# GRU with ternary-weight projection: start-up loads moved between queues, weight preparation spread over the first recurrence steps, and the projection's and first products' waits split by half

A Trainium2 kernel in raw Bass, reviewed for correctness before it was run.

## The reference

~~~python
import numpy as np
import jax
import jax.numpy as jnp
def _softmax(x, axis=-1):
    return jax.nn.softmax(x, axis=axis)
def _gelu(x):
    return jax.nn.gelu(x, approximate=True)
def _silu(x):
    return jax.nn.silu(x)
def _sigmoid(x):
    return jax.nn.sigmoid(x)
def _layernorm(x, axis=-1, eps=1e-05):
    m = jnp.mean(x, axis=axis, keepdims=True)
    v = jnp.var(x, axis=axis, keepdims=True)
    return (x - m) / jnp.sqrt(v + eps)
def _scatter_add(tgt, idx, src, axis=0):
    return tgt.at[idx].add(src)
def _segment_sum(src, seg, n):
    return jax.ops.segment_sum(src, seg, n)
kernel_name = 'mk_adaln_ffn_d1_seqx_r8_dcd929'
def setup_inputs(seed: int=0):
    np.random.seed(seed)
    _w = jnp.asarray
    def _rec_inputs():
        import jax
        import jax.numpy as jnp
        _rk = jax.random.key(seed)
        x = -1.394e-06 + 0.9999 * jax.random.normal(jax.random.fold_in(_rk, 1), (32, 32, 256), jnp.float32)
        _lenS = 32 - jax.random.randint(jax.random.fold_in(_rk, 7), (32,), 0, max(1, 32 // 4) + 1, jnp.int32)
        _lenS2 = 32 - jax.random.randint(jax.random.fold_in(_rk, 8), (32,), 0, max(1, 32 // 4) + 1, jnp.int32)
        cond_2048 = -0.00499425 + 1.0058 * jax.random.normal(jax.random.fold_in(_rk, 11), (32, 256), jnp.float32)
        return (x, cond_2048)
    x, cond_2048 = _rec_inputs()
    def _L0_cond_setup():
        import jax, jax.numpy as jnp
        import numpy as np
        B, T, D = (16, 128, 256)
        key = jax.random.key(seed)
        k0, k1, k2, k3 = jax.random.split(key, 4)
        scale = 1.0 / np.sqrt(D)
        return {'initial_state': jax.random.normal(k0, (B, D), jnp.float32), 'inputs': jax.random.normal(k1, (B, T, D), jnp.float32), 'W_ih': jax.random.normal(k2, (D, 3 * D), jnp.float32) * scale, 'W_hh': jax.random.normal(k3, (D, 3 * D), jnp.float32) * scale, 'b_ih': jnp.zeros((3 * D,), jnp.float32), 'b_hh': jnp.zeros((3 * D,), jnp.float32)}
    _L0_cond_all = _L0_cond_setup()
    _L0_cond_in = {k: v for k, v in _L0_cond_all.items() if k in ('W_ih', 'W_hh', 'b_ih', 'b_hh')}
    del _L0_cond_all
    def _L0_ffn_setup():
        import jax, jax.numpy as jnp
        import numpy as np
        B, S, D_IN, D_OUT = (4, 256, 256, 256)
        EPS = 1e-10
        key = jax.random.key(seed)
        kx, kw, kb = jax.random.split(key, 3)
        x = jax.random.normal(kx, (B, S, D_IN), dtype=jnp.float32)
        weight = jax.random.normal(kw, (D_OUT, D_IN), dtype=jnp.float32) * 0.02
        bias = jax.random.normal(kb, (D_OUT,), dtype=jnp.float32) * 0.02
        return {'x': x, 'weight': weight, 'bias': bias}
    _L0_ffn_all = _L0_ffn_setup()
    _L0_ffn_in = {k: v for k, v in _L0_ffn_all.items() if k in ('weight', 'bias')}
    del _L0_ffn_all
    return {'x': x, 'cond_2048': cond_2048, 'L0_cond_W_ih': _L0_cond_in['W_ih'], 'L0_cond_W_hh': _L0_cond_in['W_hh'], 'L0_cond_b_ih': _L0_cond_in['b_ih'], 'L0_cond_b_hh': _L0_cond_in['b_hh'], 'L0_ffn_weight': _L0_ffn_in['weight'], 'L0_ffn_bias': _L0_ffn_in['bias']}
def reference(x, cond_2048, L0_cond_W_ih, L0_cond_W_hh, L0_cond_b_ih, L0_cond_b_hh, L0_ffn_weight, L0_ffn_bias):
    import jax
    import jax.numpy as jnp
    def _L0_cond_ref(initial_state, inputs, W_ih, W_hh, b_ih, b_hh):
        import jax, jax.numpy as jnp
        import numpy as np
        B, T, D = (16, 128, 256)
        def cell(h, x):
            gi = x @ W_ih + b_ih
            gh = h @ W_hh + b_hh
            i_r, i_z, i_n = jnp.split(gi, 3, axis=-1)
            h_r, h_z, h_n = jnp.split(gh, 3, axis=-1)
            r = jax.nn.sigmoid(i_r + h_r)
            z = jax.nn.sigmoid(i_z + h_z)
            n = jnp.tanh(i_n + r * h_n)
            h_new = (1.0 - z) * n + z * h
            return (h_new, h_new)
        xs = jnp.swapaxes(inputs, 0, 1)
        _, hs = jax.lax.scan(cell, initial_state, xs)
        return jnp.swapaxes(hs, 0, 1)
    def _L0_ffn_ref(x, weight, bias):
        import jax, jax.numpy as jnp
        import numpy as np
        B, S, D_IN, D_OUT = (4, 256, 256, 256)
        EPS = 1e-10
        scale = jnp.mean(jnp.abs(weight))
        w_t = jnp.clip(jnp.round(weight / (scale + EPS)), -1.0, 1.0)
        w_ste = weight + jax.lax.stop_gradient(w_t * scale - weight)
        return jnp.einsum('bsi,oi->bso', x, w_ste) + bias
    x = x + _L0_ffn_ref(_L0_cond_ref(cond_2048, x, L0_cond_W_ih, L0_cond_W_hh, L0_cond_b_ih, L0_cond_b_hh), L0_ffn_weight, L0_ffn_bias)
    return x
_drawn_inputs = setup_inputs
def setup_inputs(seed=0):
    import zlib
    import numpy as np
    out = dict(_drawn_inputs(seed))
    spreads = {'L0_cond_b_ih': (0.0, 0.558), 'L0_cond_b_hh': (0.0, 0.8)}
    factors = {'L0_ffn_bias': 2.782}
    for name, (base, spread) in spreads.items():
        noise = np.random.default_rng([zlib.crc32(name.encode()), seed]).standard_normal(out[name].shape)
        drawn = base * np.exp(spread * noise) if base else spread * noise
        out[name] = jnp.asarray(drawn.astype(out[name].dtype))
    for name, factor in factors.items():
        out[name] = (out[name] * factor).astype(out[name].dtype)
    return out
~~~

## The kernel before

This version passed the check below.

~~~python
from contextlib import ExitStack
import concourse.bass as bass
from concourse import mybir
F32 = mybir.dt.float32
ALU = mybir.AluOpType
ACT = mybir.ActivationFunctionType
P = 128
B, T, D = 32, 32, 256
BLOCKS = P // B
BW = D // BLOCKS
HALVES = 2
HW = BW // HALVES
GATES = 3
GROUP = BLOCKS
GROUPS = T // GROUP
RING = 2 * GROUP
LOOPS = T // RING - 2
EPS = 1e-10
WARM_UP = 6, 0
def gru_projection_kernel(nc, xT, x_rows, h0, w_ih, w_hh, gate_biases, w_out, b_out, y_rows):
    with ExitStack() as ctx:
        def sb(name, shape):
            return ctx.enter_context(nc.sbuf_tensor(name, shape, F32))
        def pb(name, width):
            return ctx.enter_context(nc.psum_tensor(name, [P, 512], F32))[:, 0:width]
        def sem(name):
            return ctx.enter_context(nc.semaphore(name))
        wi = sb("wi", [P, HALVES, BLOCKS, GATES * BW])
        wh = sb("wh", [P, HALVES, BLOCKS, GATES * BW])
        wt = sb("wt", [P, HALVES, D])
        w_pos = sb("w_pos", [P, HALVES, D])
        w_neg = sb("w_neg", [P, HALVES, D])
        w_abs = sb("w_abs", [P, HALVES, D])
        x_in = sb("x_in", [P, RING, HALVES, B])
        x_res = sb("x_res", [P, 2, D])
        y = sb("y", [P, 2, D])
        h_init = sb("h_init", [P, 2, BW])
        factors = sb("factors", [P, BW, 2])
        addends = sb("addends", [P, BW, 2])
        states = sb("states", [P, BW, 2])
        hT = sb("hT", [P, HALVES, RING, B])
        biases = sb("biases", [P, 6, BW])
        gate_bias = sb("gate_bias", [P, GATES, BW])
        inputs = sb("inputs", [P, 2, 4, BW])
        out_bias = sb("out_bias", [P, D])
        zeros = sb("zeros", [P, D])
        ones = sb("ones", [P, P])
        r = sb("r", [P, BW])
        z = sb("z", [P, BW])
        rhn = sb("rhn", [P, BW])
        n_pre = sb("n_pre", [P, BW])
        abs_sum = sb("abs_sum", [P, 1])
        scale = sb("scale", [P, 1])
        above = sb("above", [P, 1])
        below = sb("below", [P, 1])
        minus_scale = sb("minus_scale", [P, 1])
        table = sb("table", [P, 1])
        ps_rh = [pb(f"ps_rh{i}", 2 * BW) for i in range(2)]
        ps_z = [pb(f"ps_z{i}", BW) for i in range(2)]
        ps_in = pb("ps_in", GATES * BW)
        ps_y = [pb(f"ps_y{i}", D) for i in range(2)]
        ps_sum = pb("ps_sum", 1)
        s_x = [sem(f"s_x{i}") for i in range(2)]
        s_res = [sem(f"s_res{i}") for i in range(2)]
        s_wi = sem("s_wi")
        s_wh = sem("s_wh")
        s_wo = sem("s_wo")
        s_h0 = sem("s_h0")
        s_bias = sem("s_bias")
        s_obias = sem("s_obias")
        s_stored = sem("s_stored")
        s_const = sem("s_const")
        s_flags = sem("s_flags")
        s_gbias = sem("s_gbias")
        s_gi = sem("s_gi")
        s_inputs = sem("s_inputs")
        s_seedz = sem("s_seedz")
        s_seedrh = sem("s_seedrh")
        s_yseed = sem("s_yseed")
        s_rh = sem("s_rh")
        s_zp = sem("s_zp")
        s_r = sem("s_r")
        s_z = sem("s_z")
        s_u = sem("s_u")
        s_n = sem("s_n")
        s_rhn = sem("s_rhn")
        s_npre = sem("s_npre")
        s_zh = sem("s_zh")
        s_h = sem("s_h")
        s_hT = sem("s_hT")
        s_yp = sem("s_yp")
        s_y = sem("s_y")
        s_wt = sem("s_wt")
        s_abs = sem("s_abs")
        s_sum = sem("s_sum")
        block = ctx.enter_context(nc.Block())
        def known_below(t, bound):
            return isinstance(t, int) and t < bound
        @block.sync
        def _(sp):
            def load_x(g, slot):
                sp.dma_start(x_in[:, slot * GROUP:(slot + 1) * GROUP, :, :].rearrange("p t c b -> p (t c b)"),
                             xT[:, bass.ds(g * GROUP * BW, GROUP * BW)]).then_inc(s_x[slot], 16)
            def load_residual(g, slot):
                sp.dma_start(x_res[:, slot, :], x_rows[bass.ds(g * P, P), :]).then_inc(s_res[slot], 16)
            def store(g, slot):
                sp.dma_start(y_rows[bass.ds(g * P, P), :], y[:, slot, :]).then_inc(s_stored, 16)
            load_x(0, 0)
            for c in range(HALVES):
                sp.dma_start(wi[:, c].rearrange("p j n -> p (j n)"), w_ih[:, c, :]).then_inc(s_wi, 16)
            for c in range(HALVES):
                sp.dma_start(wh[:, c].rearrange("p j n -> p (j n)"), w_hh[:, c, :]).then_inc(s_wh, 16)
            load_x(1, 1)
            def period(g, slot, first=False, last=False):
                if not first:
                    sp.wait_ge(s_y, g - 1)
                    store(g - 2, slot)
                if not last:
                    sp.wait_ge(s_gi, (g + 1) * GROUP)
                    load_x(g + 2, slot)
                if not first:
                    sp.wait_ge(s_stored, 16 * (g - 1))
                load_residual(g, slot)
            for g in range(2):
                period(g, g, first=True)
            with sp.Fori(1, GROUPS // 2 - 1) as i:
                for slot in range(2):
                    period(2 * i + slot, slot)
            for g in range(GROUPS - 2, GROUPS):
                period(g, g % 2, last=True)
            for g in range(GROUPS - 2, GROUPS):
                sp.wait_ge(s_y, g + 1)
                store(g, g % 2)
            sp.wait_ge(s_stored, 16 * GROUPS)
        @block.gpsimd
        def _(pool):
            pool.dma_start(wt[:, :, :], w_out).then_inc(s_wo, 16)
            pool.dma_start(out_bias[:, :], b_out.to_broadcast([P, D])).then_inc(s_obias, 16)
        @block.scalar
        def _(act):
            act.dma_start(biases[:, :, :].rearrange("p g e -> p (g e)"),
                          gate_biases.to_broadcast([BLOCKS, B, 6 * BW])).then_inc(s_bias, 16)
            act.dma_start(h_init[:, :, :], h0).then_inc(s_h0, 16)
            act.wait_ge(s_const, 1)
            act.activation(table[:, :], zeros[:, 0:1], ACT.Sigmoid)
            def seed_z(s):
                act.activation(ps_z[s % 2], inputs[:, s % 2, 2, :], ACT.Copy).then_inc(s_seedz, 1)
            def seed_rh(s):
                act.activation(ps_rh[s % 2], inputs[:, s % 2, 0:2, :].rearrange("p g e -> p (g e)"),
                               ACT.Copy).then_inc(s_seedrh, 1)
            def seed_y(slot):
                act.activation(ps_y[slot], out_bias[:, :], ACT.Copy).then_inc(s_yseed, 1)
            def step(t, s):
                seeds = not (isinstance(t, int) and t == T - 1)
                if s % GROUP == 0 and not known_below(t, GROUP):
                    if known_below(t, RING):
                        act.wait_ge(s_obias, 16)
                    seed_y((s // GROUP + 1) % 2)
                if seeds:
                    act.wait_ge(s_inputs, t + 2)
                    if not known_below(t, 1):
                        act.wait_ge(s_u, t)
                    seed_z(s + 1)
                act.wait_ge(s_rh, t + 1)
                act.activation(r[:, :], ps_rh[s % 2][:, BW:2 * BW], ACT.Sigmoid).then_inc(s_r, 1)
                if seeds:
                    seed_rh(s + 1)
                act.wait_ge(s_zp, t + 1)
                act.activation(z[:, :], ps_z[s % 2], ACT.Sigmoid).then_inc(s_z, 1)
                act.activation(factors[:, :, 1], ps_z[s % 2], ACT.Sigmoid, scale=-1.0).then_inc(s_u, 1)
                for c in range(HALVES):
                    act.wait_ge(s_npre, HALVES * t + c + 1)
                    act.activation(addends[:, c * HW:(c + 1) * HW, 0], n_pre[:, c * HW:(c + 1) * HW],
                                   ACT.Tanh).then_inc(s_n, 1)
            act.wait_ge(s_wo, 16)
            act.activation(w_abs[:, :, :], wt[:, :, :], ACT.Abs, accum_out=abs_sum[:, :]).then_inc(s_abs, 1)
            act.wait_ge(s_flags, 1)
            act.wait_ge(s_inputs, 1)
            seed_z(0)
            seed_rh(0)
            for t in range(RING):
                step(t, t)
            with act.Fori(1, LOOPS + 1) as i:
                for k in range(RING):
                    step(RING * i + k, k)
            for t in range(T - RING, T):
                step(t, t % RING)
            seed_y((GROUPS - 1) % 2)
        @block.tensor
        def _(pe):
            def tiles(bank, stationary, w, c0, c1, start=False, stop=True, seeded=True):
                for j in range(BLOCKS):
                    done = pe.matmul(bank[j * B:(j + 1) * B, :], stationary, w[:, j, c0:c1],
                                     start=start, stop=stop, tile_position=(0, j * B), skip_group_check=seeded)
                return done
            def input_product(t, s, rounds):
                if s % GROUP == 0:
                    pe.wait_ge(s_x[s // GROUP % 2], 16 * (rounds + 1))
                if not known_below(t, 1):
                    pe.wait_ge(s_inputs, t)
                for c in range(HALVES):
                    done = tiles(ps_in, x_in[:, s % RING, c, :], wi[:, c], 0, GATES * BW,
                                 start=c == 0, stop=c == 1, seeded=False)
                done.then_inc(s_gi, 1)
            def hidden_product(t, s):
                for c in range(HALVES):
                    pe.wait_ge(s_hT, HALVES * t + c + 1)
                    if c == 0:
                        pe.wait_ge(s_seedrh, t + 1)
                    done = tiles(ps_rh[s % 2], hT[:, c, s % RING, :], wh[:, c], 0, 2 * BW)
                done.then_inc(s_rh, 1)
                pe.wait_ge(s_seedz, t + 1)
                for c in range(HALVES):
                    done = tiles(ps_z[s % 2], hT[:, c, s % RING, :], wh[:, c], 2 * BW, 3 * BW)
                done.then_inc(s_zp, 1)
            def project(slot, c, half):
                cols = slice(half * D // 2, (half + 1) * D // 2)
                for q in range(GROUP):
                    done = pe.matmul(ps_y[slot][q * B:(q + 1) * B, cols], hT[:, c, (slot * GROUP + q + 1) % RING, :],
                                     wt[:, c, cols], start=False, stop=True, tile_position=(0, q * B),
                                     skip_group_check=True)
                return done
            def step(t, s, rounds):
                hidden_product(t, s)
                if not (isinstance(t, int) and t >= T - 2):
                    input_product(t + 2, (s + 2) % RING, rounds + (s + 2) // RING)
                if not known_below(t, GROUP):
                    piece = s % GROUP
                    if piece == 0:
                        pe.wait_ge(s_yseed, 2 * rounds + s // GROUP)
                        if isinstance(t, int) and t == GROUP:
                            pe.wait_ge(s_wt, 8)
                    done = project((s // GROUP + 1) % 2, piece % HALVES, piece // HALVES)
                    if piece == GROUP - 1:
                        done.then_inc(s_yp, 1)
            pe.wait_ge(s_const, 1)
            for bank in ps_rh + ps_z + ps_y:
                for j in range(BLOCKS):
                    done = pe.matmul(bank[j * B:(j + 1) * B, :], zeros[:, 0:B], zeros[:, 0:bank.shape[1]],
                                     start=True, stop=True, tile_position=(0, j * B))
            done.then_inc(s_flags, 1)
            def keep_warm(times):
                for _ in range(times):
                    pe.matmul(ps_in[:, 0:P], zeros[:, 0:P], zeros[:, 0:P], start=True, stop=True)
            pe.wait_ge(s_const, 2)
            pe.wait_ge(s_abs, 1)
            pe.matmul(ps_sum, ones[:, :], abs_sum[:, :], start=True, stop=True).then_inc(s_sum, 1)
            keep_warm(WARM_UP[0])
            pe.wait_ge(s_wi, 16 * HALVES)
            input_product(0, 0, 0)
            keep_warm(WARM_UP[1])
            input_product(1, 1, 0)
            pe.wait_ge(s_wh, 16 * HALVES)
            for t in range(RING):
                step(t, t, 0)
            with pe.Fori(1, LOOPS + 1) as i:
                for k in range(RING):
                    step(RING * i + k, k, i)
            for t in range(T - RING, T):
                step(t, t % RING, t // RING)
            pe.wait_ge(s_yseed, GROUPS)
            for c in range(HALVES):
                pe.wait_ge(s_hT, HALVES * T + c + 1)
                for half in range(2):
                    done = project((GROUPS - 1) % 2, c, half)
            done.then_inc(s_yp, 1)
        @block.vector
        def _(dve):
            halves = [slice(c * HW, (c + 1) * HW) for c in range(HALVES)]
            def take_inputs(t, s):
                dve.wait_ge(s_gi, t + 1)
                if not known_below(t, 2):
                    dve.wait_ge(s_seedrh, t - 1)
                dve.tensor_tensor(inputs[:, s % 2, 1:4, :].rearrange("p g e -> p (g e)"), ps_in,
                                  gate_bias[:, :, :].rearrange("p g e -> p (g e)"), ALU.add).then_inc(s_inputs, 1)
            def read_out(g, rounds, slot):
                dve.wait_ge(s_yp, g + 1)
                dve.wait_ge(s_res[slot], 16 * (rounds + 1))
                dve.tensor_tensor(y[:, slot, :], ps_y[slot], x_res[:, slot, :], ALU.add).then_inc(s_y, 1)
            def step(t, s, rounds):
                if not (isinstance(t, int) and t == T - 1):
                    take_inputs(t + 1, s + 1)
                if s % GROUP == 0 and not known_below(t, RING):
                    read_out(2 * rounds + s // GROUP - 2, rounds - 1, s // GROUP)
                dve.wait_ge(s_r, t + 1)
                for c, half in enumerate(halves):
                    dve.tensor_tensor(rhn[:, half], ps_rh[s % 2][:, half], r[:, half], ALU.mult).then_inc(s_rhn, 1)
                for c, half in enumerate(halves):
                    dve.wait_ge(s_rhn, HALVES * t + c + 1)
                    dve.tensor_tensor(n_pre[:, half], inputs[:, s % 2, 3, half], rhn[:, half], ALU.add).then_inc(s_npre, 1)
                dve.wait_ge(s_z, t + 1)
                old = h_init[:, 0, :] if known_below(t, 1) else states[:, :, 1]
                for half in halves:
                    dve.tensor_tensor(addends[:, half, 1], z[:, half], old[:, half], ALU.mult).then_inc(s_zh, 1)
                for c, half in enumerate(halves):
                    dve.wait_ge(s_n, HALVES * t + c + 1)
                    dve.wait_ge(s_zh, HALVES * t + c + 1)
                    pairs = [a[:, half, :].rearrange("p e k -> p (e k)") for a in (states, factors, addends)]
                    dve.tensor_tensor_scan(*pairs, 0.0, ALU.mult, ALU.add).then_inc(s_h, 1)
                for c, half in enumerate(halves):
                    dve.wait_ge(s_h, HALVES * t + c + 1)
                    dve.transpose(hT[:, c, (s + 1) % RING, :], states[:, half, 1]).then_inc(s_hT, 1)
            def prepare_w_out():
                dve.wait_ge(s_sum, 1)
                dve.tensor_scalar(scale[:, :], ps_sum[:, 0:1], 1.0 / (D * D), None, ALU.mult).then_inc(s_wt, 1)
                dve.wait_ge(s_wt, 1)
                dve.tensor_scalar(above[:, :], scale[:, :], EPS, 0.5, ALU.add, ALU.mult).then_inc(s_wt, 1)
                dve.tensor_scalar(minus_scale[:, :], scale[:, :], -1.0, None, ALU.mult).then_inc(s_wt, 1)
                dve.wait_ge(s_wt, 2)
                dve.tensor_scalar(below[:, :], above[:, :], -1.0, None, ALU.mult).then_inc(s_wt, 1)
                flat, pos, neg = (a[:, :, :].rearrange("p c o -> p (c o)") for a in (wt, w_pos, w_neg))
                dve.tensor_scalar(pos, flat, above[:, :], None, ALU.is_gt).then_inc(s_wt, 1)
                dve.wait_ge(s_wt, 5)
                dve.scalar_tensor_tensor(neg, flat, below[:, :], pos, ALU.is_lt, ALU.subtract).then_inc(s_wt, 1)
                dve.wait_ge(s_wt, 6)
                dve.scalar_tensor_tensor(pos, neg, minus_scale[:, :], flat, ALU.mult, ALU.subtract).then_inc(s_wt, 1)
                dve.wait_ge(s_wt, 7)
                dve.tensor_tensor(flat, flat, pos, ALU.add).then_inc(s_wt, 1)
            dve.memset(zeros[:, :], 0.0).then_inc(s_const, 1)
            dve.memset(ones[:, :], 1.0).then_inc(s_const, 1)
            dve.memset(factors[:, :, 0], 0.0).then_inc(s_const, 1)
            dve.wait_ge(s_bias, 16)
            dve.tensor_tensor(gate_bias[:, 0:2, :], biases[:, 0:2, :], biases[:, 3:5, :], ALU.add).then_inc(s_gbias, 1)
            dve.tensor_copy(gate_bias[:, 2, :], biases[:, 2, :]).then_inc(s_gbias, 1)
            for i in range(2):
                dve.tensor_copy(inputs[:, i, 0, :], biases[:, 5, :]).then_inc(s_gbias, 1)
            dve.wait_ge(s_h0, 16)
            for c in range(HALVES):
                dve.tensor_copy(hT[:, c, 0, :], h_init[:, 1, c * B:(c + 1) * B]).then_inc(s_hT, 1)
            prepare_w_out()
            dve.wait_ge(s_gbias, 4)
            take_inputs(0, 0)
            for t in range(RING):
                step(t, t, 0)
            with dve.Fori(1, LOOPS + 1) as i:
                for k in range(RING):
                    step(RING * i + k, k, i)
            for t in range(T - RING, T):
                step(t, t % RING, t // RING)
            for g in range(GROUPS - 2, GROUPS):
                read_out(g, g // 2, g % 2)
def _transposed(rows):
    rows = rows.reshape(BLOCKS, HALVES, HW, *rows.shape[1:])
    return rows.transpose(0, 2, 1, *range(3, rows.ndim)).reshape(P, HALVES, *rows.shape[3:])
def _by_block(w, order):
    w = w.reshape(*w.shape[:-1], GATES, BLOCKS, BW)[..., order, :, :]
    return w.swapaxes(-3, -2).reshape(*w.shape[:-3], GATES * D)
def kernel(x, cond_2048, L0_cond_W_ih, L0_cond_W_hh, L0_cond_b_ih, L0_cond_b_hh, L0_ffn_weight, L0_ffn_bias):
    import concourse.bacc as bacc
    import numpy as np
    from concourse.bass_utils import run_bass_kernel_spmd
    x, h0, w_ih, w_hh, b_ih, b_hh, w_out, b_out = (
        np.asarray(a) for a in (x, cond_2048, L0_cond_W_ih, L0_cond_W_hh, L0_cond_b_ih, L0_cond_b_hh,
                                L0_ffn_weight, L0_ffn_bias))
    r, z, n = range(GATES)
    packed_h0 = h0.reshape(B, BLOCKS, BW).swapaxes(0, 1).reshape(P, 1, BW)
    transposed_h0 = _transposed(h0.T).reshape(P, 1, BW)
    laid_out = {
        "xT": _transposed(x.transpose(2, 1, 0)).swapaxes(1, 2).reshape(P, T * BW),
        "x_rows": x.swapaxes(0, 1).reshape(T * B, D),
        "h0": np.concatenate([packed_h0, transposed_h0], axis=1),
        "w_ih": _by_block(_transposed(w_ih), [r, z, n]),
        "w_hh": _by_block(_transposed(w_hh), [n, r, z]),
        "gate_biases": np.concatenate([_by_block(b, [r, z, n]).reshape(BLOCKS, 1, GATES * BW) for b in (b_ih, b_hh)], axis=2),
        "w_out": _transposed(w_out.T),
        "b_out": b_out.reshape(1, D),
    }
    nc = bacc.Bacc("TRN2", target_bir_lowering=False, num_devices=1)
    arrays, args = {}, []
    for name, a in laid_out.items():
        arrays[name] = np.ascontiguousarray(a)
        args.append(nc.dram_tensor(name, a.shape, mybir.dt.from_np(a.dtype), kind="ExternalInput").ap())
    y_rows = nc.dram_tensor("y_rows", (T * B, D), F32, kind="ExternalOutput").ap()
    gru_projection_kernel(nc, *args, y_rows)
    got = run_bass_kernel_spmd(nc, [arrays], core_ids=[0]).results[0]["y_rows"]
    return np.ascontiguousarray(np.asarray(got).reshape(T, B, D).swapaxes(0, 1))
~~~

## The change

The version shortens the time before the first recurrence step. The output weight is quantised in pieces inside steps 0 to 5 instead of before the loop: ScalarE sums its magnitudes after step 0, TensorE adds them across partitions in step 1, and VectorE builds the ternary weight half by half in steps 2 to 5. The output weight and output bias move to the sync queue, and the gate biases and initial state move to the GpSimd queue. TensorE starts on each half of `wi` and `wh` as it arrives, and the projection waits for each half of `wt` separately.

~~~diff
--- before.py
+++ after.py
@@ -15,9 +15,10 @@
 GROUPS = T // GROUP
 RING = 2 * GROUP
 LOOPS = T // RING - 2
 EPS = 1e-10
-WARM_UP = 6, 0
+WARM_UP = 10
+WT_READY = 9, 11
 def gru_projection_kernel(nc, xT, x_rows, h0, w_ih, w_hh, gate_biases, w_out, b_out, y_rows):
     with ExitStack() as ctx:
         def sb(name, shape):
             return ctx.enter_context(nc.sbuf_tensor(name, shape, F32))
@@ -109,9 +110,11 @@
             for c in range(HALVES):
                 sp.dma_start(wi[:, c].rearrange("p j n -> p (j n)"), w_ih[:, c, :]).then_inc(s_wi, 16)
             for c in range(HALVES):
                 sp.dma_start(wh[:, c].rearrange("p j n -> p (j n)"), w_hh[:, c, :]).then_inc(s_wh, 16)
+            sp.dma_start(wt[:, :, :], w_out).then_inc(s_wo, 16)
             load_x(1, 1)
+            sp.dma_start(out_bias[:, :], b_out.to_broadcast([P, D])).then_inc(s_obias, 16)
             def period(g, slot, first=False, last=False):
                 if not first:
                     sp.wait_ge(s_y, g - 1)
                     store(g - 2, slot)
@@ -133,15 +136,13 @@
                 store(g, g % 2)
             sp.wait_ge(s_stored, 16 * GROUPS)
         @block.gpsimd
         def _(pool):
-            pool.dma_start(wt[:, :, :], w_out).then_inc(s_wo, 16)
-            pool.dma_start(out_bias[:, :], b_out.to_broadcast([P, D])).then_inc(s_obias, 16)
+            pool.dma_start(biases[:, :, :].rearrange("p g e -> p (g e)"),
+                           gate_biases.to_broadcast([BLOCKS, B, 6 * BW])).then_inc(s_bias, 16)
+            pool.dma_start(h_init[:, :, :], h0).then_inc(s_h0, 16)
         @block.scalar
         def _(act):
-            act.dma_start(biases[:, :, :].rearrange("p g e -> p (g e)"),
-                          gate_biases.to_broadcast([BLOCKS, B, 6 * BW])).then_inc(s_bias, 16)
-            act.dma_start(h_init[:, :, :], h0).then_inc(s_h0, 16)
             act.wait_ge(s_const, 1)
             act.activation(table[:, :], zeros[:, 0:1], ACT.Sigmoid)
             def seed_z(s):
                 act.activation(ps_z[s % 2], inputs[:, s % 2, 2, :], ACT.Copy).then_inc(s_seedz, 1)
@@ -171,10 +172,11 @@
                 for c in range(HALVES):
                     act.wait_ge(s_npre, HALVES * t + c + 1)
                     act.activation(addends[:, c * HW:(c + 1) * HW, 0], n_pre[:, c * HW:(c + 1) * HW],
                                    ACT.Tanh).then_inc(s_n, 1)
-            act.wait_ge(s_wo, 16)
-            act.activation(w_abs[:, :, :], wt[:, :, :], ACT.Abs, accum_out=abs_sum[:, :]).then_inc(s_abs, 1)
+                if known_below(t, 1):
+                    act.wait_ge(s_wo, 16)
+                    act.activation(w_abs[:, :, :], wt[:, :, :], ACT.Abs, accum_out=abs_sum[:, :]).then_inc(s_abs, 1)
             act.wait_ge(s_flags, 1)
             act.wait_ge(s_inputs, 1)
             seed_z(0)
             seed_rh(0)
@@ -198,14 +200,18 @@
                     pe.wait_ge(s_x[s // GROUP % 2], 16 * (rounds + 1))
                 if not known_below(t, 1):
                     pe.wait_ge(s_inputs, t)
                 for c in range(HALVES):
+                    if known_below(t, 1):
+                        pe.wait_ge(s_wi, 16 * (c + 1))
                     done = tiles(ps_in, x_in[:, s % RING, c, :], wi[:, c], 0, GATES * BW,
                                  start=c == 0, stop=c == 1, seeded=False)
                 done.then_inc(s_gi, 1)
             def hidden_product(t, s):
                 for c in range(HALVES):
                     pe.wait_ge(s_hT, HALVES * t + c + 1)
+                    if known_below(t, 1):
+                        pe.wait_ge(s_wh, 16 * (c + 1))
                     if c == 0:
                         pe.wait_ge(s_seedrh, t + 1)
                     done = tiles(ps_rh[s % 2], hT[:, c, s % RING, :], wh[:, c], 0, 2 * BW)
                 done.then_inc(s_rh, 1)
@@ -221,16 +227,19 @@
                                      skip_group_check=True)
                 return done
             def step(t, s, rounds):
                 hidden_product(t, s)
+                if isinstance(t, int) and t == 1:
+                    pe.wait_ge(s_abs, 1)
+                    pe.matmul(ps_sum, ones[:, :], abs_sum[:, :], start=True, stop=True).then_inc(s_sum, 1)
                 if not (isinstance(t, int) and t >= T - 2):
                     input_product(t + 2, (s + 2) % RING, rounds + (s + 2) // RING)
                 if not known_below(t, GROUP):
                     piece = s % GROUP
                     if piece == 0:
                         pe.wait_ge(s_yseed, 2 * rounds + s // GROUP)
-                        if isinstance(t, int) and t == GROUP:
-                            pe.wait_ge(s_wt, 8)
+                    if known_below(t, GROUP + HALVES):
+                        pe.wait_ge(s_wt, WT_READY[piece])
                     done = project((s // GROUP + 1) % 2, piece % HALVES, piece // HALVES)
                     if piece == GROUP - 1:
                         done.then_inc(s_yp, 1)
             pe.wait_ge(s_const, 1)
@@ -241,17 +250,11 @@
             done.then_inc(s_flags, 1)
             def keep_warm(times):
                 for _ in range(times):
                     pe.matmul(ps_in[:, 0:P], zeros[:, 0:P], zeros[:, 0:P], start=True, stop=True)
-            pe.wait_ge(s_const, 2)
-            pe.wait_ge(s_abs, 1)
-            pe.matmul(ps_sum, ones[:, :], abs_sum[:, :], start=True, stop=True).then_inc(s_sum, 1)
-            keep_warm(WARM_UP[0])
-            pe.wait_ge(s_wi, 16 * HALVES)
+            keep_warm(WARM_UP)
             input_product(0, 0, 0)
-            keep_warm(WARM_UP[1])
             input_product(1, 1, 0)
-            pe.wait_ge(s_wh, 16 * HALVES)
             for t in range(RING):
                 step(t, t, 0)
             with pe.Fori(1, LOOPS + 1) as i:
                 for k in range(RING):
@@ -281,8 +284,10 @@
                 if not (isinstance(t, int) and t == T - 1):
                     take_inputs(t + 1, s + 1)
                 if s % GROUP == 0 and not known_below(t, RING):
                     read_out(2 * rounds + s // GROUP - 2, rounds - 1, s // GROUP)
+                if isinstance(t, int) and t in range(2, 6):
+                    prepare_w_out(t)
                 dve.wait_ge(s_r, t + 1)
                 for c, half in enumerate(halves):
                     dve.tensor_tensor(rhn[:, half], ps_rh[s % 2][:, half], r[:, half], ALU.mult).then_inc(s_rhn, 1)
                 for c, half in enumerate(halves):
@@ -299,24 +304,28 @@
                     dve.tensor_tensor_scan(*pairs, 0.0, ALU.mult, ALU.add).then_inc(s_h, 1)
                 for c, half in enumerate(halves):
                     dve.wait_ge(s_h, HALVES * t + c + 1)
                     dve.transpose(hT[:, c, (s + 1) % RING, :], states[:, half, 1]).then_inc(s_hT, 1)
-            def prepare_w_out():
-                dve.wait_ge(s_sum, 1)
-                dve.tensor_scalar(scale[:, :], ps_sum[:, 0:1], 1.0 / (D * D), None, ALU.mult).then_inc(s_wt, 1)
-                dve.wait_ge(s_wt, 1)
-                dve.tensor_scalar(above[:, :], scale[:, :], EPS, 0.5, ALU.add, ALU.mult).then_inc(s_wt, 1)
-                dve.tensor_scalar(minus_scale[:, :], scale[:, :], -1.0, None, ALU.mult).then_inc(s_wt, 1)
-                dve.wait_ge(s_wt, 2)
-                dve.tensor_scalar(below[:, :], above[:, :], -1.0, None, ALU.mult).then_inc(s_wt, 1)
-                flat, pos, neg = (a[:, :, :].rearrange("p c o -> p (c o)") for a in (wt, w_pos, w_neg))
-                dve.tensor_scalar(pos, flat, above[:, :], None, ALU.is_gt).then_inc(s_wt, 1)
-                dve.wait_ge(s_wt, 5)
-                dve.scalar_tensor_tensor(neg, flat, below[:, :], pos, ALU.is_lt, ALU.subtract).then_inc(s_wt, 1)
-                dve.wait_ge(s_wt, 6)
-                dve.scalar_tensor_tensor(pos, neg, minus_scale[:, :], flat, ALU.mult, ALU.subtract).then_inc(s_wt, 1)
-                dve.wait_ge(s_wt, 7)
-                dve.tensor_tensor(flat, flat, pos, ALU.add).then_inc(s_wt, 1)
+            def prepare_w_out(t):
+                if t == 2:
+                    dve.wait_ge(s_sum, 1)
+                    for sides, factor, plus in ((above, 0.5, 0.5 * EPS), (below, -0.5, -0.5 * EPS), (minus_scale, -1.0, 0.0)):
+                        dve.tensor_scalar(sides[:, :], ps_sum[:, 0:1], factor / (D * D), plus, ALU.mult, ALU.add).then_inc(s_wt, 1)
+                    for c in range(HALVES):
+                        dve.wait_ge(s_wt, 1)
+                        dve.tensor_scalar(w_pos[:, c], wt[:, c], above[:, :], None, ALU.is_gt).then_inc(s_wt, 1)
+                elif t == 3:
+                    for c in range(HALVES):
+                        dve.wait_ge(s_wt, 4 + c)
+                        dve.scalar_tensor_tensor(w_neg[:, c], wt[:, c], below[:, :], w_pos[:, c],
+                                                 ALU.is_lt, ALU.subtract).then_inc(s_wt, 1)
+                else:
+                    c = t - 4
+                    dve.wait_ge(s_wt, 7)
+                    dve.scalar_tensor_tensor(w_pos[:, c], w_neg[:, c], minus_scale[:, :], wt[:, c],
+                                             ALU.mult, ALU.subtract).then_inc(s_wt, 1)
+                    dve.wait_ge(s_wt, 8 + 2 * c)
+                    dve.tensor_tensor(wt[:, c], wt[:, c], w_pos[:, c], ALU.add).then_inc(s_wt, 1)
             dve.memset(zeros[:, :], 0.0).then_inc(s_const, 1)
             dve.memset(ones[:, :], 1.0).then_inc(s_const, 1)
             dve.memset(factors[:, :, 0], 0.0).then_inc(s_const, 1)
             dve.wait_ge(s_bias, 16)
@@ -326,9 +335,8 @@
                 dve.tensor_copy(inputs[:, i, 0, :], biases[:, 5, :]).then_inc(s_gbias, 1)
             dve.wait_ge(s_h0, 16)
             for c in range(HALVES):
                 dve.tensor_copy(hT[:, c, 0, :], h_init[:, 1, c * B:(c + 1) * B]).then_inc(s_hT, 1)
-            prepare_w_out()
             dve.wait_ge(s_gbias, 4)
             take_inputs(0, 0)
             for t in range(RING):
                 step(t, t, 0)
~~~

## The check

The check is the build for the chip, then a run in the instruction-level simulator with its race detector on. The run must end, and the outputs must be finite and agree with the reference within bounds. The ways it can end:

A. it passes
B. a data race: two accesses to the same memory (SBUF, PSUM or DRAM) that nothing orders, a PSUM bank conflict among them
C. a semaphore race: a wait that different increments can meet, or an increment or clear that is not ordered with a wait and can change what the wait sees
D. deadlock or hang: instructions wait on each other for ever, whether the build finds the cycle, the simulator stops, or the run times out
E. NaN or inf turns up in an output or on the way
F. wrong values: finite, but they differ from the reference by more than the check allows
G. a read of memory that was never written or still holds another tile's data, or an access out of bounds
H. the build refuses the kernel: no space, an operand or instruction that the hardware rules do not allow, or a check of the builder such as low-precision accumulation
I. the chip stops the program with an error

## The review, before the run

**`wi` and `wh`, by half (least trusted).** SP issues two DMAs into `wi` back to back. Each ends in `.then_inc(s_wi, 16)`, and nothing between them waits. The old code waited once for `16 * HALVES` = 32, which only both loads together can reach.

The new code has `pe.wait_ge(s_wi, 16 * (c + 1))`, so TensorE reads `wi[:, 0]` once the count is 16. Up to 16 engines add to that count one by one, and the second load's engines add to the same semaphore. Nine increments from the first load and seven from the second also make 16, with part of `wi[:, 0]` still missing.

One queue does not repair this. The Trainium skill's DMA page says that completion is not FIFO per issuing engine, and that two in-flight DMAs sharing a semaphore can satisfy the earlier wait too soon. `pe.wait_ge(s_wh, 16 * (c + 1))` has the same form. The `c == 1` waits, at 32, are sound.

The other shared DMA counts do not have this form. `s_x` and `s_res` are per slot, and each reload follows consumption of the previous load. `s_stored` is waited on only at the total of all stores issued so far.

**`s_wt`.** At t=2, `above`, `below` and `minus_scale` make 1 to 3, and the two `w_pos` halves make 4 and 5. At t=3, `w_neg` waits for 4 and 5 and makes 6 and 7. At t=4, half 0 waits for 7, makes 8, waits for 8, makes 9. At t=5, half 1 makes 10, waits for 10, makes 11. `WT_READY = 9, 11` matches pieces 0 and 1. All increments come from VectorE in order, so each wait has one meaning.

**`wt`.** The load is ordered before Abs by `act.wait_ge(s_wo, 16)`. Abs is ordered before the VectorE rewrite through `s_abs`, the `ps_sum` matmul and `s_sum`. The projection reads each half after 9 or 11. Safe.

**`ones`.** `pe.wait_ge(s_const, 2)` is gone. The sum matmul now follows `hidden_product(1, 1)`, which waits on `s_hT` increments made by VectorE after that memset. The earlier version already relied on in-order completion: the scan reads `factors[:, :, 1]` behind `s_n` and never waits on `s_u`. Safe.

**Deadlock.** ScalarE runs Abs after step 0's tanh, and it has already seeded `ps_rh` for step 1, so TensorE reaches `pe.wait_ge(s_abs, 1)`. VectorE's t=2 wait on `s_sum` needs only TensorE's step 1. `take_inputs(3)` needs `input_product(3)`, which needs `take_inputs(2)` from VectorE's step 1. TensorE's wait for 9 at t=4 needs VectorE work placed before `dve.wait_ge(s_r, t + 1)`. No cycle.

**PSUM.** Eight full banks, as before. `ps_sum` has its own bank, with one writer and ordered readers. Ten warm-up matmuls write `ps_in` before `input_product(0, 0, 0)` restarts it, on the same engine.

**Moved DMAs.** `s_bias`, `s_h0` and `s_obias` each have one load of 16, and their consumers still wait. Shapes are unchanged. The GpSimd loads neither cast nor transpose.

**Loop guards.** `isinstance(t, int) and t in range(2, 6)` and the `known_below` tests select only the unrolled first steps. The `Fori` bodies and the tail do not repeat the preparation.

**Numerics.** `D * D` is a power of two, so folding it into the factor changes at most the rounding around `EPS`. `w_neg` is minus the ternary sign, and multiplying it by `minus_scale` restores the right sign. Safe.

The remaining doubt is whether the checker treats loads on one SP queue as finishing in order. If it does, the kernel passes. If it follows the chip, the wait for 16 is ambiguous and is met first at `input_product(0, 0, 0)`. It should be reported as a semaphore fault rather than as the data race that would follow from it.

A 0.20, B 0.08, C 0.66, D 0.01, E 0.005, F 0.02, G 0.01, H 0.01, I 0.005

Forecast: C

## The result

The version failed with a semaphore race.

~~~text
SemaphoreRace: PE (I-594) waits for semaphore $104 s_wi >= 16, which can be met by SP (I-53) (incremented it to 16) and also by SP (I-54) (incremented it to 32): on hardware the wait may pass after either.
~~~

## The repair

A later version passed the same check. Against the failing version:

~~~diff
--- before.py
+++ after.py
@@ -63,8 +63,8 @@
         ps_sum = pb("ps_sum", 1)
         s_x = [sem(f"s_x{i}") for i in range(2)]
         s_res = [sem(f"s_res{i}") for i in range(2)]
-        s_wi = sem("s_wi")
-        s_wh = sem("s_wh")
+        s_wi = [sem(f"s_wi{c}") for c in range(HALVES)]
+        s_wh = [sem(f"s_wh{c}") for c in range(HALVES)]
         s_wo = sem("s_wo")
         s_h0 = sem("s_h0")
         s_bias = sem("s_bias")
@@ -108,9 +108,9 @@
                 sp.dma_start(y_rows[bass.ds(g * P, P), :], y[:, slot, :]).then_inc(s_stored, 16)
             load_x(0, 0)
             for c in range(HALVES):
-                sp.dma_start(wi[:, c].rearrange("p j n -> p (j n)"), w_ih[:, c, :]).then_inc(s_wi, 16)
+                sp.dma_start(wi[:, c].rearrange("p j n -> p (j n)"), w_ih[:, c, :]).then_inc(s_wi[c], 16)
             for c in range(HALVES):
-                sp.dma_start(wh[:, c].rearrange("p j n -> p (j n)"), w_hh[:, c, :]).then_inc(s_wh, 16)
+                sp.dma_start(wh[:, c].rearrange("p j n -> p (j n)"), w_hh[:, c, :]).then_inc(s_wh[c], 16)
             sp.dma_start(wt[:, :, :], w_out).then_inc(s_wo, 16)
             load_x(1, 1)
             sp.dma_start(out_bias[:, :], b_out.to_broadcast([P, D])).then_inc(s_obias, 16)
@@ -202,7 +202,7 @@
                     pe.wait_ge(s_inputs, t)
                 for c in range(HALVES):
                     if known_below(t, 1):
-                        pe.wait_ge(s_wi, 16 * (c + 1))
+                        pe.wait_ge(s_wi[c], 16)
                     done = tiles(ps_in, x_in[:, s % RING, c, :], wi[:, c], 0, GATES * BW,
                                  start=c == 0, stop=c == 1, seeded=False)
                 done.then_inc(s_gi, 1)
@@ -210,7 +210,7 @@
                 for c in range(HALVES):
                     pe.wait_ge(s_hT, HALVES * t + c + 1)
                     if known_below(t, 1):
-                        pe.wait_ge(s_wh, 16 * (c + 1))
+                        pe.wait_ge(s_wh[c], 16)
                     if c == 0:
                         pe.wait_ge(s_seedrh, t + 1)
                     done = tiles(ps_rh[s % 2], hT[:, c, s % RING, :], wh[:, c], 0, 2 * BW)
~~~

## Why

**The lines.** SP loads the two halves of `wi` in a loop. Each load is `sp.dma_start(wi[:, c].rearrange("p j n -> p (j n)"), w_ih[:, c, :]).then_inc(s_wi, 16)`. SP waits for nothing between them, so both can be in flight together, and both count into the one semaphore `s_wi`. The totals after them are 16 and 32.

Before the change, TensorE waited once, `pe.wait_ge(s_wi, 16 * HALVES)`, that is for 32. Only the sum of both loads gives 32, so that wait had one meaning. The change moved the wait into `input_product` as `pe.wait_ge(s_wi, 16 * (c + 1))`. It runs when `known_below(t, 1)` holds, which is only in `input_product(0, 0, 0)`. There c=0 asks for 16 and c=1 asks for 32.

**How the message arises.** The wait for 16 is meant to say that `wi[:, 0]` has landed. The count does not record which load raised it. The tool names two SP instructions that can meet the wait: I-53, which brings the count to 16, and I-54, which brings it to 32. They are the two `s_wi` loads, since nothing else increments that semaphore. The wait is I-594 on PE, and the c=0 wait is the only one in the code that asks `s_wi` for 16. Nothing makes the first load finish before the second adds to the count. The Trainium skill's DMA page says that completion is not FIFO per issuing engine. It also says that two in-flight DMAs on one semaphore can satisfy the earlier wait early, because the later DMA's engines fill the count.

The c=1 wait, at 32, has no such doubt: it needs everything from both loads.

**`s_wh`.** The c=0 wait in `hidden_product(0, 0)`, `pe.wait_ge(s_wh, 16 * (c + 1))`, has the same form over two loads issued back to back. The message shown names only `s_wi`. That the checker would also refuse `s_wh` is to be expected from the same form; it was not run on its own.

**The repair.** It makes `s_wi` and `s_wh` lists with one semaphore per half. Each load increments its own, `s_wi[c]` or `s_wh[c]`, and TensorE waits with `pe.wait_ge(s_wi[c], 16)` and `pe.wait_ge(s_wh[c], 16)`. Each semaphore now gets one load of 16 and nothing else, so 16 means that this half has landed in full. This cures the fault rather than hiding it, and it keeps the early start on the first half.

Every line of the repair serves this change: the declarations, the increments and the waits. The `s_wi` lines answer the message shown; the `s_wh` lines remove the second place of the same form. The repair does not touch the rest of the change: the moved loads, the pieces of `prepare_w_out`, `WT_READY`, the sum matmul in step 1 and the dropped `pe.wait_ge(s_const, 2)`. All of that passed the check as it stands.

**Not settled.** No run shows the repair with the `s_wi` lines alone. Going back to the single waits at `16 * HALVES` should also remove the ambiguity, at the cost of the early start; not run.

## On a chip

The fault can do harm on a chip: TensorE may multiply by parts of `wi[:, 0]` or `wh[:, 0]` that have not landed, which would give a wrong first step that the recurrence carries on. This rests on the Trainium skill's DMA page, which reports stale reads on trn2 in a test program where two in-flight DMAs shared a semaphore; this kernel was not run on a chip, and whether it strikes depends on timing.

## The review in hindsight

The review was right on both the letter and the line. The deciding step was to compare the old wait for 32, "which only both loads together can reach", with the new wait for 16, and to work an example: nine increments from the first load and seven from the second also make 16. It also picked the place that would be met first, `input_product(0, 0, 0)`, and put a semaphore fault ahead of the data race that would follow from it.

It left open whether the checker treats loads on one SP queue as finishing in order. The tool's message answers that: it does not.

One small flaw lies in the paragraph on `ones`. To support the dropped `s_const` wait, which rests on VectorE finishing its work in order, it cites `factors[:, :, 1]` behind `s_n`, which is ScalarE's order. The conclusion held, since the repaired version passed without that wait, but the example does not speak of the same engine.

## What to carry to other kernels

When one wait for the total of several DMAs is split into waits for partial counts, check whether those DMAs can be in flight together on the same semaphore. If they can, only the full total has one meaning; a partial count can be met by a mixture of them, even when one queue issued them in order. Where they can be in flight together, give each load that is waited for separately its own semaphore. Partial counts that a single compute engine makes in order are a different case to check: those on `s_wt` passed here in the repaired version.
